# A change to a kernel

A Trainium2 kernel in raw Bass. Each change is traced through the code before it is run; then its result is given, and at the end why.

## The inputs

From the reference program:

~~~python
kernel_name = 'mk_adj_resnorm_d1_adj_256_2a7fae'
_drawn_inputs = setup_inputs
def setup_inputs(seed: int = 0):
    np.random.seed(seed)
    _w = jnp.asarray
    def _rec_inputs():
        import jax
        import jax.numpy as jnp
        _gk = jax.random.key(seed)
        x = -0.0005207 + 1.001 * jax.random.normal(jax.random.fold_in(_gk, 1), (8, 2048, 256), jnp.float32)
        _w = (1.0 + jnp.arange(2048, dtype=jnp.float32)) ** -0.5
        _w = _w / _w.mean()
        _pij = jnp.clip(0.0078125 * _w[:, None] * _w[None, :], 0.0, 1.0)
        _a = jax.random.uniform(jax.random.fold_in(_gk, 2), (8, 2048, 2048)) < _pij
        adj = _a.astype(jnp.int32)
        return x, adj
    x, adj = _rec_inputs()
    def _L0_gnn_setup():
        import jax, jax.numpy as jnp
        import numpy as np
        B, N, D = (8, 1024, 256)
        H, HO = (4, 64)
        T = 5
        NEG = -1000000000.0
        EPS = 1e-06
        key = jax.random.key(seed)
        ks = jax.random.split(key, 6)
        nodes_embed = jax.random.normal(ks[0], (B, N, D), dtype=jnp.float32)
        node_adj = jax.random.randint(ks[1], (B, N, N), 0, T + 1)
        W = jax.random.normal(ks[2], (H, D, HO), dtype=jnp.float32) * (1.0 / np.sqrt(D))
        a_src = jax.random.normal(ks[3], (H, T, HO), dtype=jnp.float32) * 0.1
        a_dst = jax.random.normal(ks[4], (H, T, HO), dtype=jnp.float32) * 0.1
        bias = jnp.zeros((H, HO), dtype=jnp.float32)
        ln_gamma = jnp.ones((H, HO), dtype=jnp.float32)
        ln_beta = jnp.zeros((H, HO), dtype=jnp.float32)
        return {'nodes_embed': nodes_embed, 'node_adj': node_adj, 'W': W, 'a_src': a_src, 'a_dst': a_dst, 'bias': bias, 'ln_gamma': ln_gamma, 'ln_beta': ln_beta}
    _L0_gnn_all = _L0_gnn_setup()
    _L0_gnn_in = {k: v for k, v in _L0_gnn_all.items() if k in ('W', 'a_src', 'a_dst', 'bias', 'ln_gamma', 'ln_beta', )}
    del _L0_gnn_all
    return {
        "x": x,
        "adj": adj,
        "L0_gnn_W": _L0_gnn_in["W"],
        "L0_gnn_a_src": _L0_gnn_in["a_src"],
        "L0_gnn_a_dst": _L0_gnn_in["a_dst"],
        "L0_gnn_bias": _L0_gnn_in["bias"],
        "L0_gnn_ln_gamma": _L0_gnn_in["ln_gamma"],
        "L0_gnn_ln_beta": _L0_gnn_in["ln_beta"],
    }
def setup_inputs(seed=0):
    import zlib
    import numpy as np
    out = dict(_drawn_inputs(seed))
    spreads = {'L0_gnn_bias': (0.0, 0.1), 'L0_gnn_ln_gamma': (1.0, 0.2), 'L0_gnn_ln_beta': (0.0, 0.1)}
    factors = {}
    for name, (base, spread) in spreads.items():
        noise = np.random.default_rng([zlib.crc32(name.encode()), seed]).standard_normal(out[name].shape)
        drawn = base * np.exp(spread * noise) if base else spread * noise
        out[name] = jnp.asarray(drawn.astype(out[name].dtype))
    for name, factor in factors.items():
        out[name] = (out[name] * factor).astype(out[name].dtype)
    return out
~~~

## The kernel

This version passes the check below. Parts that the changes do not touch are left out, as marked.

~~~python
import numpy as np
from contextlib import ExitStack
import concourse.bass as bass
from concourse import mybir
F32 = mybir.dt.float32
F16 = mybir.dt.float16
BF16 = mybir.dt.bfloat16
F8 = mybir.dt.float8e4
I8 = mybir.dt.int8
U32 = mybir.dt.uint32
I32 = mybir.dt.int32
ALU = mybir.AluOpType
ACT = mybir.ActivationFunctionType
AX = mybir.AxisListType
P = 128
EDGE4 = 0x20202020
NOT_ONE4 = 0xFEFEFEFE
BIG = 2.0 ** 100
QUANTUM = 1.5 * 2.0 ** -40
SCALE = 4096.0
TINY = 2.0 ** -90
SLOPE = 0.01
EPS_HEAD = 1e-6
EPS_OUT = 1e-5
NEG = -1e9
SPAN_LIMIT = 11.0
LOW_LIMIT = 60.0
SIZE_LIMIT = 1e6
H_LIMIT = 15.9
DVE_QUARTERS = (0, 1)
DVE_STEPS = 79
POOL_STEPS = 84
UNIT_STEPS = 28
OUT_STEPS = 4
class Steps:
    def __init__(self, sem):
        self.sem, self.base, self.n = sem, 0, 0
    def rebase(self, base):
        self.base, self.n = base, 0
    def mark(self, ins):
        ins.then_inc(self.sem, 1)
        self.n += 1
        return self.base + self.n
    def after(self, eng, value):
        eng.wait_ge(self.sem, value)
    def chain(self, eng, ins):
        self.after(eng, self.mark(ins))
def wait(eng, sem, value):
    if isinstance(value, int) and value <= 0:
        return
    eng.wait_ge(sem, value)
def adj_resnorm(nc, *tensors):
    with nc.sbuf_tensor("flag", [1, 1], I32) as flag:
        fast_pass(nc, flag, *tensors)
        general_pass(nc, flag, *tensors)
def fast_pass(nc, flag, x, adj, w, a_src, a_dst, bias, gamma, beta, out):
    NB, N, D = x.shape
    H, _, HO = w.shape
    assert (N, D, H, HO) == (2048, 256, 4, 64)
    KB = D // P
    Q = N // 512
    TILES = N // P
    HALF = N // 2
    UNITS = 2 * H
    HT = HALF // P
    E1 = HO + 1
    EX = HO + 2
    WE = H * EX
    ctx = ExitStack()
    with ctx:
        def sb(name, shape, dt):
            return ctx.enter_context(nc.sbuf_tensor(name, shape, dt))
        def psum(name, shape):
            return ctx.enter_context(nc.psum_tensor(name, shape, F32))
        def sem(name):
            return ctx.enter_context(nc.semaphore(name))
# ... lines 77 to 101 left out
        rowf = [sb(f"rowf{i}", [P, H, TILES], F32) for i in range(2)]
        pm = sb("pm", [P, 16], F32)
        mx = sb("mx", [16, 1], F32)
        mmb = sb("mmb", [P, 16], F32)
# ... lines 106 to 128 left out
        rows_d = nc.dram_tensor("score_rows", [NB, 2 * H, N], F32).ap()
        mx_d = nc.dram_tensor("score_bounds", [NB, 16], F32).ap()
# ... lines 131 to 151 left out
        mx_done = sem("mx_done")
        row_done = sem("row_done")
        dd_done = sem("dd_done")
        exp_done = sem("exp_done")
        bx_done = sem("bx_done")
        d_done = sem("d_done")
        xtot_done = sem("xtot_done")
        x_prep = sem("x_prep")
        fin1 = sem("fin1")
        fin2 = sem("fin2")
        var1 = sem("var1")
        std1 = sem("std1")
        ln1 = sem("ln1")
        res = sem("res")
        var2 = sem("var2")
        std2 = sem("std2")
        y_done = sem("y_done")
        v_step = sem("v_step")
        p_step = sem("p_step")
        v_cmp = sem("v_cmp")
        hs_done = sem("hs_done")
        scale_done = sem("scale_done")
        settled_at = sem("settled_at")
        flag_in = sem("flag_in")
        flag_sum = sem("flag_sum")
        flag_set = sem("flag_set")
        TP_W, TP_X0, TP_PM0, TP_M0, TP_START, TP_BATCH = 0, 4, 12, 18, 28, 30
        TP_AT = {0: ["m5"], 1: ["m6", "x0"], 2: ["m7", "x1", "x2"], 3: ["x3", "m8"], 4: ["pm", "m9"],
                 5: ["m10"], 6: ["m11"], 7: ["m12"]}
        body_use, at = {}, 0
        for k in range(UNITS):
            for what in TP_AT[k]:
                body_use[what] = at
                at += 6 if what == "pm" else 2
        assert at == TP_BATCH
        def tp_at(b, what, last=False):
            return b * TP_BATCH + (TP_START + body_use[what] - (2 if last and what == "m7" else 0))
        def row_chunk(b, m, s):
            return one(adj, b)[512 * (m // 2):512 * (m // 2) + 512, :].rearrange("(p c) j -> p c j", c=4)[:, 2 * (m % 2) + s, :]
        def one(t, b):
            if isinstance(b, int):
                return t[b]
            return t[bass.ds(b, 1)].rearrange("o n d -> (o n) d")
        def nodes(t, b, q):
            return one(t, b)[512 * q:512 * q + 512, :].rearrange("(p c) d -> p c d", c=4)
        def words(t):
            return t[:].rearrange("p q i c -> p q (i c)").bitcast(U32)
        def loop_batches(eng, steps, per_batch, batch):
            batch(0, 0, True, NB == 1)
            base = steps.base + steps.n if steps else 0
            pairs = (NB - 2) // 2
            assert NB % 2 == 0
            if pairs:
                with eng.Fori(0, pairs) as j:
                    for i in range(2):
                        if steps:
                            steps.rebase((2 * j + i) * per_batch + base)
                        batch(2 * j + (1 + i), (1 + i) % 2, False, False)
                        assert not steps or steps.n == per_batch, steps.n
                if steps:
                    steps.rebase(base + (NB - 2) * per_batch)
            batch(NB - 1, (NB - 1) % 2, False, True)
        def settled(eng):
            eng.sem_inc(settled_at, 1)
        block = ctx.enter_context(nc.Block())
        @block.sync
        def _(sp):
            def load_x(b, j, last_use):
                wait(sp, tp_full, last_use)
                sp.dma_start(xs[:], nodes(x, b, j)).then_inc(x_in, 16)
            def load_scores(b, k, n):
                half, h = k // H, k % H
                wait(sp, u_done, 4 * (n - 1))
                wait(sp, gl_done, 4 * (n - 1))
                src = one(rows_d, b)[2 * h:2 * h + 1, half * HALF:(half + 1) * HALF]
                sp.dma_start(sB[k % 2][:], src.to_broadcast([P, HALF])).then_inc(sB_in[k % 2], 16)
            def bounds_and_rows(b, nb):
                sp.wait_ge(mx_done, nb + 1)
                dst = one_mx(b)
                sp.dma_start(dst.rearrange("o m -> m o"), mx[:]).then_inc(mx_out, 16)
                sp.wait_ge(mx_out, 16 * nb + 16)
                sp.dma_start(mmb[:], one_mx(b).to_broadcast([P, 16])).then_inc(mx_in, 16)
                for r in range(2):
                    sp.wait_ge(row_done, 2 * nb + r + 1)
                    sp.dma_start(one(rows_d, b)[:, r * HALF:(r + 1) * HALF],
                                 rowb[r].rearrange("p k i -> p (k i)")).then_inc(rows_out, 16)
                sp.wait_ge(rows_out, 32 * nb + 32)
            def one_mx(b):
                return mx_d[b:b + 1] if isinstance(b, int) else mx_d[bass.ds(b, 1)]
            def load_res(b, half, n):
                for g in range(2):
                    wait(sp, y_out, 16 * n)
                    sp.dma_start(xr[:, 4 * g:4 * g + 4, :], nodes(x, b, 2 * half + g)).then_inc(xr_in, 16)
            def store_res(b, half, n):
                sp.wait_ge(y_done, n + 1)
                for g in range(2):
                    sp.dma_start(nodes(out, b, 2 * half + g), xr[:, 4 * g:4 * g + 4, :]).then_inc(y_out, 16)
            for kb in range(KB):
                sp.dma_start(We[:, kb, :, 0:HO], w[:, kb * P:(kb + 1) * P, :].rearrange("h p e -> p h e")
                             ).then_inc(const_in, 16)
            sp.dma_start(aa[0:H, :], a_src[:, 0, :]).then_inc(const_in, 16)
            sp.dma_start(aa[H:2 * H, :], a_dst[:, 0, :]).then_inc(const_in, 16)
            for dst, src in ((gammaB[:], gamma), (betaB[:], beta), (biasB[:].rearrange("p h e -> p (h e)"), bias)):
                sp.dma_start(dst, src.rearrange("(o h) e -> o (h e)", o=1).to_broadcast([P, D])).then_inc(const_in, 16)
            load_x(0, 0, 0)
            for j in range(1, Q):
                load_x(0, j, TP_X0 + 2 * j)
            bounds_and_rows(0, 0)
            load_scores(0, 0, 0)
            load_scores(0, 1, 1)
            def batch(b, par, first, last):
                for k in range(UNITS):
                    n = UNITS * b + k
                    if k == 0 and not first:
                        store_res(b - 1, 0, 2 * b - 2)
                        load_res(b - 1, 1, 4 * b - 2)
                    if k == 3 and not first:
                        store_res(b - 1, 1, 2 * b - 1)
                    if k == 4:
                        load_res(b, 0, 4 * b)
                    if not last and k in (0, 2, 3):
                        for j in {0: (0,), 2: (1, 2), 3: (3,)}[k]:
                            load_x(b + 1, j, tp_at(b, f"x{j - 1}") + 2 if j else (TP_X0 + 8 if first else tp_at(b - 1, "x3") + 2))
                    if not last and k == 4:
                        bounds_and_rows(b + 1, b + 1)
                    if k + 2 < UNITS:
                        load_scores(b, k + 2, n + 2)
                    elif not last:
                        load_scores(b + 1, k + 2 - UNITS, n + 2)
            loop_batches(sp, None, 0, batch)
            store_res(NB - 1, 0, 2 * NB - 2)
            load_res(NB - 1, 1, 4 * NB - 2)
            store_res(NB - 1, 1, 2 * NB - 1)
            sp.wait_ge(y_out, 16 * 4 * NB)
        @block.gpsimd
        def _(pool):
            ps = Steps(p_step)
            def load_adj(b, m, taken):
                for i in range(2):
                    wait(pool, tp_free, taken - 1 + i)
                    pool.dma_start(stage[i][:], row_chunk(b, m, i)).then_inc(adj_in[i], 16)
            def prep_operands(b, par, h, branches=(0, 1)):
                if 0 in branches:
                    pool.wait_ge(bx_done, b + 1)
                    pool.wait_ge(rows_out, 32 * b + 32)
                    wait(pool, acc_full, 4 * (UNITS * b + h - 3))
                    pool.wait_ge(hs_done, b + 1)
                    settled(pool)
                    ps.chain(pool, nc.gpsimd.tensor_scalar(hs[:, h, :], hsN[:, h, :], 1.0, 0.0, ALU.mult, ALU.add))
                G8 = TILES // 2
                for j in branches:
                    for g in range(2):
# ... lines 304 to 317 left out
            def combine(b, par, n, k, g):
                half, h = k // H, k % H
                t0 = half * HT + 4 * g
                if (k, g) == (0, 0):
                    pool.wait_ge(exp_done, 3 * b + 3)
                pool.wait_ge(acc_free, 4 * n + 2 * g + 2)
                a = accS[g][:].rearrange("p t (j s e) -> p t j s e", j=2, s=2)
                hi, lower = a[:, :, :, 0, :], a[:, :, 1, 0, :]
                ps.chain(pool, nc.gpsimd.tensor_tensor(hi, hi, a[:, :, :, 1, :], ALU.add))
                ps.chain(pool, nc.gpsimd.tensor_tensor(
                    lower, lower, rowf[par][:, h, t0:t0 + 4].unsqueeze(2).to_broadcast([P, 4, E1]), ALU.mult))
                nc.gpsimd.tensor_tensor(a[:, :, 0, 0, :], a[:, :, 0, 0, :], lower, ALU.add).then_inc(fin1, 1)
                pool.wait_ge(fin1, 2 * n + g + 1)
            def bc(t):
                return t[:].unsqueeze(1).to_broadcast([P, HT, D])
            def residual_in(n):
                pool.wait_ge(xr_in, 32 * n + 32)
                ps.chain(pool, nc.gpsimd.tensor_tensor(xr[:], xr[:], bc(betaB), ALU.add))
            def residual(par, half, n):
                v = hx[par][:, half * HT:(half + 1) * HT, :, 0:HO]
                g = gammaB[:].rearrange("p (h e) -> p h e", h=H).unsqueeze(1).to_broadcast([P, HT, H, HO])
                pool.wait_ge(ln1, n + 1)
                ps.chain(pool, nc.gpsimd.tensor_tensor(v, v, g, ALU.mult))
                y = xr[:].rearrange("p t (h e) -> p t h e", h=H)
                nc.gpsimd.tensor_tensor(y, y, v, ALU.add).then_inc(res, 1)
                pool.wait_ge(res, n + 1)
            ps.chain(pool, nc.gpsimd.memset(ident[:], 0.0))
            load_adj(0, 0, 0)
            nc.gpsimd.affine_select(out=ident[:], in_=ident[:], compare_op=ALU.not_equal, fill=1.0,
                                    base=0, pattern=[[-1, P]], channel_multiplier=1).then_inc(made, 1)
            for m in range(1, 3):
                load_adj(0, m, TP_M0 + 2 * m)
            pool.wait_ge(const_in, 16 * 7)
            prep_operands(0, 0, 0)
            for m in range(3, 6):
                load_adj(0, m, TP_M0 + 2 * m)
            prep_operands(0, 0, 1)
            prep_operands(0, 0, 2, (0,))
            def batch(b, par, first, last):
                for k in range(UNITS):
                    n = UNITS * b + k
                    if k == 0 and not first:
                        load_adj(b, 5, tp_at(b - 1, "m12") + 2)
                    elif k in (1, 2):
                        load_adj(b, k + 5, tp_at(b, f"m{k + 4}") + 2)
                    elif k > 2 and not last:
                        load_adj(b + 1, k - 3, tp_at(b, f"m{k + 4}") + 2)
                    before = {0: (b, par, 2, (1,)), 1: (b, par, 3, (1,))}.get(k)
                    after = {0: [(b, par, 3, (0,))]}.get(k, [])
                    if k in (6, 7) and not last:
                        before = (b + 1, 1 - par, k - 6, (1 if k == 6 else 0,))
                    if k == 5 and not last:
                        after = [(b + 1, 1 - par, 0, (0,))]
                    if k == 7 and not last:
                        after = [(b + 1, 1 - par, 1, (1,)), (b + 1, 1 - par, 2, (0,))]
                    if k == 0 and not first:
                        combine(b - 1, 1 - par, n - 1, UNITS - 1, 1)
                    elif k > 0:
                        combine(b, par, n - 1, k - 1, 1)
                    if before:
                        prep_operands(*before)
                    combine(b, par, n, k, 0)
                    if k == 1 and not first:
                        residual_in(2 * b - 1)
                        residual(1 - par, 1, 2 * b - 1)
                    if k == 4:
                        residual_in(2 * b)
                    if k == 6:
                        residual(par, 0, 2 * b)
                    for operands in after:
                        prep_operands(*operands)
            loop_batches(pool, ps, POOL_STEPS, batch)
            combine(NB - 1, (NB - 1) % 2, UNITS * NB - 1, UNITS - 1, 1)
            residual_in(2 * NB - 1)
            residual((NB - 1) % 2, 1, 2 * NB - 1)
        @block.scalar
        def _(act):
            def compare(b, k, n, q):
                h = k % H
                if q == 0:
                    act.wait_ge(d_done, b + 1)
                    act.wait_ge(sB_in[k % 2], n_half(b, k) * 16 + 16)
                wait(act, gl_done, 4 * n + q - 1)
                settled(act)
                for c in range(3 if q in DVE_QUARTERS else 4):
                    last = nc.scalar.activation(Us[q % 2][:, :, c], sB[k % 2][:], ACT.Relu,
                                                bias=dpos[:, h, 4 * q + c:4 * q + c + 1], scale=BIG, saturate=False)
                last.then_inc(u_done, 1)
            def n_half(b, k):
                return (UNITS // 2) * b + k // 2
            def take(n, p):
                act.wait_ge(acc_full, 4 * n + p + 1)
                if p % 2 == 0:
                    wait(act, fin2, 2 * n + p // 2 - 1)
                b0 = 2 * p % 4
                nc.scalar.copy(accS[p // 2][:, b0:b0 + 2, :], acc[:, b0:b0 + 2, 0:4 * E1]).then_inc(acc_free, 1)
            def take_h(b, par, t):
                v = TILES * b + t
                if t % (TILES // 2) == 0:
                    wait(act, res, 2 * b - (3 if t == 0 else 2))
                act.wait_ge(h_full, v + 1)
                nc.scalar.copy(hx[par][:, t, :, :].rearrange("p h e -> p (h e)"), hp[:, t % 2, 0:WE]).then_inc(h_out, 1)
# ... lines 420 to 425 left out
            def deviation(n, src, dst, src_sem, dst_sem):
                act.wait_ge(src_sem, n + 1)
                nc.scalar.activation(dst, src, ACT.Sqrt).then_inc(dst_sem, 1)
# ... lines 429 to 433 left out
            def stat(which):
                return (vv[:], rs2[:], var2, std2) if which else (lnA[:, 3, :], rs1[:], var1, std1)
            def batch(b, par, first, last):
                for k in range(UNITS):
                    n = UNITS * b + k
                    for q in range(5):
                        if q < 4 and k + 1 < UNITS:
                            compare(b, k + 1, n + 1, q)
                        elif q < 4 and not last:
                            compare(b + 1, 0, n + 1, q)
                        if q > 0:
                            take(n, q - 1)
                        projected = {(2, 1): 0, (2, 3): 1, (3, 1): 2, (4, 1): 3}.get((k, q))
                        if projected is not None and not last:
                            for c in range(4):
                                take_h(b + 1, 1 - par, 4 * projected + c)
                        if q == 2 and not last and k == 5:
                            factors(b + 1, 1 - par)
                    if k in (0, 2) and not first:
                        deviation(2 * b - 1, *stat(k))
                    if k in (4, 7):
                        deviation(2 * b, *stat(k - 4))
            loop_batches(act, None, 0, batch)
            deviation(2 * NB - 1, *stat(0))
            deviation(2 * NB - 1, *stat(1))
        @block.tensor
        def _(pe):
            def tp_bank(u):
                wait(pe, tp_free, u - 1)
            def turn_x(b, j, u):
                pe.wait_ge(x_in, 16 * (Q * b + j) + 16)
                for kb in range(KB):
                    tp_bank(u + kb)
                    for c in range(4):
                        last = nc.tensor.transpose(tp[:, kb, c * P:(c + 1) * P], xs[:, c, kb * P:(kb + 1) * P], ident[:])
                    last.then_inc(tp_full, 1)
            def project(b, j, u):
                pe.wait_ge(tp_free, u + 2)
                for c in range(4):
                    v = TILES * b + 4 * j + c
                    wait(pe, h_out, v - 1)
                    for kb in range(KB):
                        last = nc.tensor.matmul(hp[:, c % 2, 0:WE], xT[:, kb, c * P:(c + 1) * P],
                                                We[:, kb, :, :].rearrange("p h e -> p (h e)"),
                                                start=(kb == 0), stop=(kb == KB - 1))
                    last.then_inc(h_full, 1)
            def turn_scores(b, u):
                pe.wait_ge(pm_done, b + 1)
                tp_bank(u)
                nc.tensor.transpose(tp[0:16, 0, 0:P], pm[:], ident[:]).then_inc(tp_full, 1)
                pe.wait_ge(sd_done, b + 1)
                for r in range(4):
                    tp_bank(u + 1 + r)
                    for c in range(4):
                        last = nc.tensor.transpose(tp[0:8, (1 + r) % 2, c * P:(c + 1) * P],
                                                   sd[:, 4 * r + c, :, :].rearrange("p h s -> p (h s)"), ident[:])
                    last.then_inc(tp_full, 1)
                pe.wait_ge(xtot_done, b + 1)
                tp_bank(u + 5)
                for kb in range(KB):
                    last = nc.tensor.matmul(tp[:, 1, 0:WE], xtot[:, kb:kb + 1].to_broadcast([P, P]),
                                            We[:, kb, :, :].rearrange("p h e -> p (h e)"),
                                            start=(kb == 0), stop=(kb == KB - 1))
                last.then_inc(tp_full, 1)
            def turn_adj(b, m, u):
                for i in range(2):
                    pe.wait_ge(adj_in[i], 16 * (8 * b + m) + 16)
                    tp_bank(u + i)
                    for q in range(Q):
                        last = nc.tensor.transpose(tp[:, i, q * P:(q + 1) * P],
                                                   stage[i][:, 512 * q:512 * q + 512].bitcast(F32), ident[:])
                    last.then_inc(tp_full, 1)
            def sums(n, k, t):
                h, buf, bank = k % H, k % 2, t % 4
                for q in range(Q):
                    for c in range(4):
                        first = q == 0 and c == 0
                        nc.tensor.matmul(acc[:, bank, 0:2 * E1], Gm[buf][:, q, t * P:(t + 1) * P, c],
                                         Xh[h][:, 4 * q + c, 0:2 * E1], start=first, stop=False, skip_group_check=True)
                        last = nc.tensor.matmul(acc[:, bank, 2 * E1:4 * E1], Lm[buf][:, q, t * P:(t + 1) * P, c],
                                                Xh[h][:, 4 * q + c, 2 * E1:4 * E1], start=False,
                                                stop=(q == Q - 1 and c == 3), skip_group_check=True)
                        if first:
                            nc.tensor.matmul(acc[:, bank, 0:E1], ones[:], hs[:, h, :], start=False, stop=False,
                                             skip_group_check=True)
                return last
            pe.wait_ge(made, 1)
            pe.wait_ge(const_in, 16 * 7)
            for kb in range(KB):
                for h in range(H):
                    last = nc.tensor.transpose(tp[0:HO, kb, h * P:(h + 1) * P], We[:, kb, h, 0:HO], ident[:])
                last.then_inc(tp_full, 1)
            tp_bank(2)
            nc.tensor.transpose(tp[0:HO, 0, 0:8], aa[:], ident[0:8, 0:8]).then_inc(tp_full, 1)
            pe.wait_ge(tp_free, 3)
            tp_bank(3)
            for kb in range(KB):
                for h in range(H):
                    last = nc.tensor.matmul(tp[:, 1, 2 * (H * kb + h):2 * (H * kb + h) + 2], xT[0:HO, kb, h * P:(h + 1) * P],
                                            aT[:, h:h + H + 1:H], start=True, stop=True)
            last.then_inc(tp_full, 1)
            pe.wait_ge(tp_free, 4)
            for j in range(Q):
                turn_x(0, j, TP_X0 + 2 * j)
                project(0, j, TP_X0 + 2 * j)
            turn_scores(0, TP_PM0)
            pe.wait_ge(dset, 1)
            for chunk in range(5):
                turn_adj(0, chunk, TP_M0 + 2 * chunk)
            def batch(b, par, first, last):
                for k in range(UNITS):
                    n = UNITS * b + k
                    def beside(p):
                        chunk = k + 5
                        if chunk < 8 and p == (0 if k == 2 else 2):
                            turn_adj(b, chunk, tp_at(b, f"m{chunk}", last))
                        if not last:
                            turned = {(1, 3): 0, (2, 1): 1, (2, 3): 2, (3, 2): 3}.get((k, p))
                            projected = {(2, 0): 0, (2, 2): 1, (3, 0): 2, (4, 0): 3}.get((k, p))
                            if turned is not None:
                                turn_x(b + 1, turned, tp_at(b, f"x{turned}"))
                            if projected is not None:
                                project(b + 1, projected, tp_at(b, f"x{projected}"))
                        if k == 4 and p == 3 and not last:
                            turn_scores(b + 1, tp_at(b, "pm"))
                        if chunk >= 8 and p == (3 if k in (3, 4) else 2) and not last:
                            turn_adj(b + 1, chunk - 8, tp_at(b, f"m{chunk}"))
                    pe.wait_ge(gl_done, 4 * n + 4)
                    if k < H:
                        pe.wait_ge(x_prep, 4 * b + k + 1)
                    for p in range(HT // 2):
                        wait(pe, acc_free, 4 * n + p - 1)
                        settled(pe)
                        sums(n, k, 2 * p)
                        sums(n, k, 2 * p + 1).then_inc(acc_full, 1)
                        beside(p)
            loop_batches(pe, None, 0, batch)
            pe.wait_ge(flag_in, 1)
            nc.tensor.matmul(tp[0:1, 0, 0:1], guard[:, 0:1], guard[:, 1:2], start=True, stop=True).then_inc(flag_sum, 1)
        @block.vector
        def _(dve):
            vs = Steps(v_step)
            V = nc.vector
            def chain(ins):
                vs.chain(dve, ins)
            def n_half(b, k):
                return (UNITS // 2) * b + k // 2
            def take_x(b, j, u):
                wait(dve, h_full, TILES * b + 4 * j)
                if j == 0:
                    wait(dve, x_prep, H * b)
                for kb in range(KB):
                    dve.wait_ge(tp_full, u + kb + 1)
                    V.tensor_scalar(xT[:, kb, :], tp[:, kb, :], 1.0, None, ALU.mult, ALU.add,
                                    accum_out=xsum[:, kb, j:j + 1]).then_inc(tp_free, 1)
            def scores(b, par):
# ... lines 590 to 593 left out
                view = sd[:].rearrange("p t h s -> p (h s) t")
                V.tensor_reduce(pm[:, 0:8], view, AX.X, ALU.max)
                V.tensor_reduce(pm[:, 8:16], view, AX.X, ALU.min, negate=True).then_inc(pm_done, 1)
                V.tensor_reduce(xtot[:], xsum[:], AX.X, ALU.add).then_inc(xtot_done, 1)
            def feature_guard(par):
                chain(V.tensor_reduce(guard[:, 2:3], hx[par][:, :, :, 0:HO], AX.XYZ, ALU.max, apply_absolute_value=True))
                chain(V.tensor_tensor(viol[:, 3:4], viol[:, 3:4], guard[:, 2:3], ALU.max))
            def bounds(u):
                dve.wait_ge(tp_full, u + 1)
                V.tensor_reduce(mx[:], tp[0:16, 0, 0:P], AX.X, ALU.max).then_inc(tp_free, 1)
                dve.wait_ge(tp_free, u + 1)
                dve.sem_inc(mx_done, 1)
            def rows(b, u):
                wait(dve, h_full, TILES * b + TILES)
                for r in range(4):
                    dve.wait_ge(tp_full, u + 2 + r)
                    V.tensor_copy(rowb[r // 2][:, r % 2, :], tp[0:8, (1 + r) % 2, :]).then_inc(tp_free, 1)
                    if r % 2:
                        dve.wait_ge(tp_free, u + 2 + r)
                        dve.sem_inc(row_done, 1)
            def mean_parts(b, u):
                dve.wait_ge(tp_full, u + 6)
                V.tensor_scalar(hf[:, :, 0:HO], tp[:, 1, 0:WE].rearrange("p (h e) -> p h e", h=H)[:, :, 0:HO], TINY,
                                None, ALU.mult).then_inc(tp_free, 1)
                dve.wait_ge(tp_free, u + 6)
                chain(V.memset(hf[:, :, HO:E1], N * TINY))
                chain(V.tensor_copy(hpart[:, 0], hf[:]))
                chain(V.tensor_tensor(hf[:], hf[:], hpart[:, 0], ALU.subtract))
                chain(V.tensor_copy(hpart[:, 1], hf[:]))
                chain(V.tensor_tensor(hpart[:, 2], hf[:], hpart[:, 1], ALU.subtract))
                wait(dve, x_prep, H * b)
                chain(V.tensor_scalar(hsN[:], hpart[:, 0], ident[:, 0:1], None, ALU.mult))
                chain(V.scalar_tensor_tensor(hsN[:], hpart[:, 1], ident[:, 1:2], hsN[:], ALU.mult, ALU.add))
                V.scalar_tensor_tensor(hsN[:], hpart[:, 2], ident[:, 2:3], hsN[:], ALU.mult, ALU.add
                                       ).then_inc(hs_done, 1)
# ... lines 629 to 642 left out
            def factors_out(b):
                dve.wait_ge(exp_done, 3 * b + 2)
                V.tensor_scalar(Bx[:], Bx[:], SCALE, None, ALU.mult).then_inc(bx_done, 1)
# ... lines 646 to 651 left out
            def take_adj(b, m, u, n_gl):
                half = m // 4
                wait(dve, gl_done, n_gl)
                for i in range(2):
                    dve.wait_ge(adj_in[i], 16 * (8 * b + m) + 16)
                    wait(dve, tp_free, u + i)
                    V.tensor_tensor(seen[:], seen[:], stage[i][:].bitcast(U32), ALU.bitwise_or)
                    at = (2 * (m % 4) + i) * P
                    dve.wait_ge(tp_full, u + i + 1)
                    V.tensor_scalar(Mt[half][:, :, at:at + P], tp[:, i, :].rearrange("p (q i) -> p q i", q=Q).bitcast(U32),
                                    5, EDGE4, ALU.logical_shift_left, ALU.bitwise_and).then_inc(tp_free, 1)
# ... lines 663 to 671 left out
            def masks(k, n, q, tp_done):
                half, buf = k // H, k % 2
                if q == 0:
                    wait(dve, acc_full, 4 * (n - 1))
                    wait(dve, tp_free, tp_done)
                if q in DVE_QUARTERS:
                    dve.wait_ge(v_cmp, len(DVE_QUARTERS) * n + DVE_QUARTERS.index(q) + 1)
                dve.wait_ge(u_done, 4 * n + q + 1)
                u = Us[q % 2][:].rearrange("p i c -> p (i c)").bitcast(U32)
                V.tensor_tensor(words(Gm[buf])[:, q], u, Mt[half][:, q], ALU.bitwise_and)
                V.scalar_tensor_tensor(words(Lm[buf])[:, q], u, 0xFFFFFFFF, Mt[half][:, q], ALU.bitwise_xor,
                                       ALU.bitwise_and).then_inc(gl_done, 1)
            def finish(par, n, k, g):
                half, h = k // H, k % H
                dve.wait_ge(fin1, 2 * n + g + 1)
                chain(V.reciprocal(rdn[:, g, :], accS[g][:, :, HO]))
                num = accS[g][:, :, 0:HO]
                chain(V.tensor_tensor(num, num, rdn[:, g, :].unsqueeze(2).to_broadcast([P, 4, HO]), ALU.mult))
                chain(V.tensor_tensor(num, num, biasB[:, h, :].unsqueeze(1).to_broadcast([P, 4, HO]), ALU.add))
                dst = hx[par][:, half * HT + 4 * g:half * HT + 4 * g + 4, h, 0:HO]
                V.scalar_tensor_tensor(dst, num, 0.0, dst, ALU.max, ALU.add).then_inc(fin2, 1)
            def head_stats(par, half, n):
                dve.wait_ge(fin2, 8 * n + 8)
                wait(dve, std1, n)
                wait(dve, ln1, n)
                for i in range(HT * H):
                    last = V.bn_stats(st[:, i, :], hx[par][:, half * HT + i // H, i % H, 0:HO])
                chain(last)
                V.tensor_tensor(lnA[:, 1, :], st[:, :, 1], st[:, :, 4], ALU.subtract)
                V.tensor_tensor(lnA[:, 2, :], st[:, :, 2], st[:, :, 5], ALU.add)
                chain(V.tensor_tensor(lnA[:, 0, :], st[:, :, 1], st[:, :, 4], ALU.add))
                V.tensor_scalar(lnA[:, 4, :], lnA[:, 0, :], 0.5, None, ALU.mult)
                chain(V.tensor_tensor(lnA[:, 1, :], lnA[:, 1, :], lnA[:, 1, :], ALU.mult))
                chain(V.scalar_tensor_tensor(lnA[:, 2, :], lnA[:, 1, :], HO / 4.0, lnA[:, 2, :], ALU.mult, ALU.add))
                V.tensor_scalar(lnA[:, 3, :], lnA[:, 2, :], 1.0 / HO, EPS_HEAD, ALU.mult, ALU.add).then_inc(var1, 1)
            def head_apply(par, half, n):
                v = hx[par][:, half * HT:(half + 1) * HT, :, 0:HO]
                bc = lambda t: t.rearrange("p (t h) -> p t h", h=H).unsqueeze(3).to_broadcast([P, HT, H, HO])
                dve.wait_ge(var1, n + 1)
                chain(V.tensor_tensor(v, v, bc(lnA[:, 4, :]), ALU.subtract))
                dve.wait_ge(std1, n + 1)
                chain(V.reciprocal(rs1[:], rs1[:]))
                V.tensor_tensor(v, v, bc(rs1[:]), ALU.mult).then_inc(ln1, 1)
            def out_stats(n):
                dve.wait_ge(res, n + 1)
                wait(dve, std2, n)
                wait(dve, y_done, n)
                for t in range(HT):
                    last = V.bn_stats(st2[:, t, :], xr[:, t, :])
                chain(last)
                settled(dve)
                for t in range(HT):
                    last = V.bn_aggr(mv[:, t, :], st2[:, t, :])
                chain(last)
                V.tensor_scalar(vv[:], mv[:, :, 1], EPS_OUT, None, ALU.add).then_inc(var2, 1)
# ... lines 727 to 748 left out
            scores(0, 0)
            bounds(TP_PM0)
            rows(0, TP_PM0)
            mean_parts(0, TP_PM0)
            for chunk in range(2):
                take_adj(0, chunk, TP_M0 + 2 * chunk, 0)
            factors_in(0)
            feature_guard(0)
            operands_d(0)
            factors_out(0)
            for chunk in range(2, 4):
                take_adj(0, chunk, TP_M0 + 2 * chunk, 0)
            for q in range(4):
                compare(0, 0, 0, q)
                masks(0, 0, q, TP_M0 + 8)
            take_adj(0, 4, TP_M0 + 8, 0)
            def batch(b, par, first, last):
                for k in range(UNITS):
                    n = UNITS * b + k
                    ahead = (b, k + 1) if k + 1 < UNITS else (b + 1, 0)
                    make = k + 1 < UNITS or not last
                    tp_done = tp_at(b, "m7", last) + 2 if ahead[1] == H else tp_at(b, "m11") + 2 if ahead[1] == 0 else 0
                    def cmp_(q):
                        if make:
                            compare(*ahead, n + 1, q)
                    def msk_(q):
                        if make:
                            masks(ahead[1], n + 1, q, tp_done)
                    def adj_():
                        chunk = k + 5
                        if chunk < 8:
                            take_adj(b, chunk, tp_at(b, f"m{chunk}", last), 4 * UNITS * b)
                        elif not last:
                            n_gl = 4 * UNITS * b + (4 * H if chunk < 12 else 4 * UNITS)
                            take_adj(b + 1, chunk - 8, tp_at(b, f"m{chunk}"), n_gl)
                    if k == 7 and not last:
                        operands_d(b + 1)
                    cmp_(0)
                    cmp_(1)
                    if k == 5 and not last:
                        factors_in(b + 1)
                    msk_(0)
                    if k > 0:
                        finish(par, n - 1, k - 1, 0)
                    elif not first:
                        finish(1 - par, n - 1, UNITS - 1, 0)
                    cmp_(2)
                    if k == 2:
                        adj_()
                    if k == 3 and not first:
                        out_apply(2 * b - 1)
                    if k == 0 and not first:
                        out_apply(2 * b - 2)
                    msk_(1)
                    cmp_(3)
                    if k > 0:
                        finish(par, n - 1, k - 1, 1)
                    elif not first:
                        finish(1 - par, n - 1, UNITS - 1, 1)
                    if k == 2 and not last:
                        take_x(b + 1, 1, tp_at(b, "x1"))
                    if k == 4 and not last:
                        scores(b + 1, 1 - par)
                    if k == 0 and not first:
                        head_stats(1 - par, 1, 2 * b - 1)
                    if k == 1 and not first:
                        head_apply(1 - par, 1, 2 * b - 1)
                    if k == 2 and not first:
                        out_stats(2 * b - 1)
                    msk_(2)
                    if k == 4:
                        head_stats(par, 0, 2 * b)
                    if k == 5:
                        head_apply(par, 0, 2 * b)
                    if k == 6 and not last:
                        feature_guard(1 - par)
                    if k == 7:
                        out_stats(2 * b)
                    if k == 5 and not last:
                        factors_out(b + 1)
                    if k not in (2, 3, 4):
                        adj_()
                    msk_(3)
                    if k in (1, 2, 3) and not last:
                        j = {1: 0, 2: 2, 3: 3}[k]
                        take_x(b + 1, j, tp_at(b, f"x{j}"))
                    if k == 4 and not last:
                        u = tp_at(b, "pm")
                        bounds(u)
                        rows(b + 1, u)
                        mean_parts(b + 1, u)
                    if k in (3, 4):
                        adj_()
            loop_batches(dve, vs, DVE_STEPS, batch)
            par = (NB - 1) % 2
            finish(par, UNITS * NB - 1, UNITS - 1, 0)
            finish(par, UNITS * NB - 1, UNITS - 1, 1)
            out_apply(2 * NB - 2)
            head_stats(par, 1, 2 * NB - 1)
            head_apply(par, 1, 2 * NB - 1)
            out_stats(2 * NB - 1)
            out_apply(2 * NB - 1)
            chain(V.tensor_scalar(seen[:], seen[:], NOT_ONE4, None, ALU.bitwise_and))
            chain(V.tensor_reduce(guard[:, 3:4], seen[:], AX.X, ALU.max))
            chain(V.tensor_scalar(guard[:, 3:4], guard[:, 3:4], 0.0, None, ALU.is_gt))
            for i, limit in enumerate((SPAN_LIMIT, LOW_LIMIT, SIZE_LIMIT, H_LIMIT)):
                last = V.tensor_scalar(viol[:, i:i + 1], viol[:, i:i + 1], limit, None, ALU.is_gt)
            chain(last)
            chain(V.tensor_reduce(guard[:, 0:1], viol[:], AX.X, ALU.max))
            V.tensor_tensor(guard[:, 0:1], guard[:, 0:1], guard[:, 3:4], ALU.max).then_inc(flag_in, 1)
            dve.wait_ge(flag_sum, 1)
            V.tensor_copy(flag[:], tp[0:1, 0, 0:1]).then_inc(flag_set, 1)
def general_pass(nc, flag, x, adj, w, a_src, a_dst, bias, gamma, beta, out):
    NB, N, D = x.shape
    H, _, HO = w.shape
    TY = a_src.shape[1]
    KB = D // P
    TILES = N // P
    ES = 2 * TY
    SC = H * ES
    ctx = ExitStack()
    with ctx:
        def sb(name, shape, dt=F32):
            return ctx.enter_context(nc.sbuf_tensor("g_" + name, shape, dt))
        def psum(name, shape):
            return ctx.enter_context(nc.psum_tensor("g_" + name, shape, F32))
        def sem(name):
            return ctx.enter_context(nc.semaphore("g_" + name))
        hx = sb("hx", [P, TILES, H, HO])
        ho = sb("ho", [P, TILES, D])
        sc = sb("sc", [P, TILES, SC])
        rows = sb("rows", [SC, N])
        dB = sb("dB", [P, TY, N])
        adjI = sb("adjI", [P, N], I32)
# ... lines 883 to 911 left out
        rows_d = nc.dram_tensor("all_score_rows", [SC, N], F32).ap()
# ... lines 913 to 935 left out
        def settled(eng):
            eng.sem_inc(settled_at, 1)
        def tile_of(t, b, r):
            return t.rearrange("b n d -> (b n) d")[bass.ds(b * N + r * P, P)]
        def units(eng, b, unit):
            for h in range(H):
                with eng.Fori(0, TILES) as r:
                    unit(b * (H * TILES) + (r + h * TILES), h, r)
        block = ctx.enter_context(nc.Block())
        @block.sync
        def _(sp):
            with sp.If(sp.value_load(flag[0:1, 0:1]) != 0):
# ... lines 948 to 958 left out
                with sp.Fori(0, NB) as b:
# ... lines 960 to 964 left out
                    sp.wait_ge(h_taken, (b + 1) * TILES + 1)
                    sp.dma_start(rows_d, rows[:]).then_inc(rows_out, 16)
                    sp.wait_ge(rows_out, (b + 1) * 16)
                    sp.sem_inc(rows_free, 1)
# ... lines 969 to 997 left out
                def rstd(index, src_sem, dst_sem):
                    pool.wait_ge(src_sem, index + 1)
                    nc.gpsimd.tensor_tensor(rs[:], vv[:], mhalf[:], ALU.pow).then_inc(dst_sem, 1)
# ... lines 1001 to 1035 left out
                def project(v):
                    pe.wait_ge(x_in, (v + 1) * 16)
                    for kb in range(KB):
                        last = nc.tensor.transpose(tr[:, 0, kb * P:(kb + 1) * P], xin[:, kb * P:(kb + 1) * P], ident[:])
                    last.then_inc(x_turned, 1)
                    pe.wait_ge(xT_done, v + 1)
                    for kb in range(KB):
                        flags = dict(start=(kb == 0), stop=(kb == KB - 1))
                        nc.tensor.matmul(pr[:, 0, 0:D], xT[:, kb], Wf[:, kb].rearrange("p h e -> p (h e)"), **flags)
                    for kb in range(KB):
                        flags = dict(start=(kb == 0), stop=(kb == KB - 1))
                        nc.tensor.matmul(pr[:, 1, 0:SC], xT[:, kb], Ws[:, kb], **flags)
                    for kb in range(KB):
                        flags = dict(start=(kb == 0), stop=(kb == KB - 1))
                        last = nc.tensor.matmul(ao[0:SC, 0:P], Ws[:, kb], xT[:, kb], **flags)
                    last.then_inc(h_full, 1)
# ... lines 1052 to 1068 left out
        def _(dve):
            V = nc.vector
            with dve.If(dve.value_load(flag[0:1, 0:1]) != 0):
# ... lines 1072 to 1085 left out
                def unit(s, u, h, r):
# ... lines 1087 to 1090 left out
                    for t in range(TY):
                        to = wt if t == 0 else part
                        s.chain(dve, V.tensor_scalar(part[:], dB[:, t, :], es[:, t:t + 1], None, ALU.add))
                        s.chain(dve, V.scalar_tensor_tensor(to[:], adjF[:], t + 1.0, part[:], ALU.is_equal, ALU.mult))
# ... lines 1095 to 1112 left out
                with dve.Fori(0, NB) as b:
                    dve.wait_ge(rows_free, b + 1)
                    settled(dve)
                    with dve.Fori(0, TILES) as t:
# ... lines 1117 to 1122 left out
                        V.tensor_copy(sc[:, bass.ds(t, 1)], pr[:, 1:2, 0:SC])
                        V.tensor_copy(rows[:, bass.ds(t * P, P)], ao[0:SC, 0:P]).then_inc(h_taken, 1)
                    dve.wait_ge(h_taken, (b + 1) * TILES + 1)
                    for h in range(H):
# ... lines 1127 to 1144 left out
_INS = ["x", "adj", "L0_gnn_W", "L0_gnn_a_src", "L0_gnn_a_dst", "L0_gnn_bias", "L0_gnn_ln_gamma", "L0_gnn_ln_beta"]
def kernel(**inputs):
# ... lines 1147 to 1152 left out
    for name in _INS:
        a = _np.ascontiguousarray(inputs[name])
        arrays[f"in_{name}_dram"] = a
        args.append(nc.dram_tensor(f"in_{name}_dram", a.shape, _mybir.dt.from_np(a.dtype), kind="ExternalInput").ap())
    out = nc.dram_tensor("out_0_dram", inputs["x"].shape, _mybir.dt.float32, kind="ExternalOutput").ap()
# ... lines 1158 to 1161 left out
~~~

## The check

Each version is built for the chip and then run in the instruction-level simulator with its race detector on. The run must end, and the outputs must be finite and agree with the reference within bounds. A version can fail by a data race, a semaphore race, a deadlock, NaN or inf, wrong values, a read of memory that it has not written, or a refusal by the build. The simulator fills memory that was never written with NaN and refuses most reads of bytes that still belong to an earlier tile.

## Change 1, to the kernel above

~~~diff
--- before.py
+++ after.py
@@ -176,8 +176,8 @@
         flag_sum = sem("flag_sum")
         flag_set = sem("flag_set")
         TP_W, TP_X0, TP_PM0, TP_M0, TP_START, TP_BATCH = 0, 4, 12, 18, 28, 30
-        TP_AT = {0: ["m5"], 1: ["m6", "x0"], 2: ["m7", "x1", "x2"], 3: ["x3", "m8"], 4: ["pm", "m9"],
-                 5: ["m10"], 6: ["m11"], 7: ["m12"]}
+        TP_AT = {0: ["m5"], 1: ["m6", "x0"], 2: ["m7", "x1", "x2"], 3: ["x3", "m8"], 4: ["pm"],
+                 5: ["m9", "m10"], 6: ["m11"], 7: ["m12"]}
         body_use, at = {}, 0
         for k in range(UNITS):
             for what in TP_AT[k]:
@@ -225,12 +225,13 @@
                 wait(sp, gl_done, 4 * (n - 1))
                 src = one(rows_d, b)[2 * h:2 * h + 1, half * HALF:(half + 1) * HALF]
                 sp.dma_start(sB[k % 2][:], src.to_broadcast([P, HALF])).then_inc(sB_in[k % 2], 16)
-            def bounds_and_rows(b, nb):
+            def pass_bounds(b, nb):
                 sp.wait_ge(mx_done, nb + 1)
                 dst = one_mx(b)
                 sp.dma_start(dst.rearrange("o m -> m o"), mx[:]).then_inc(mx_out, 16)
                 sp.wait_ge(mx_out, 16 * nb + 16)
                 sp.dma_start(mmb[:], one_mx(b).to_broadcast([P, 16])).then_inc(mx_in, 16)
+            def pass_rows(b, nb):
                 for r in range(2):
                     sp.wait_ge(row_done, 2 * nb + r + 1)
                     sp.dma_start(one(rows_d, b)[:, r * HALF:(r + 1) * HALF],
@@ -256,7 +257,8 @@
             load_x(0, 0, 0)
             for j in range(1, Q):
                 load_x(0, j, TP_X0 + 2 * j)
-            bounds_and_rows(0, 0)
+            pass_bounds(0, 0)
+            pass_rows(0, 0)
             load_scores(0, 0, 0)
             load_scores(0, 1, 1)
             def batch(b, par, first, last):
@@ -272,8 +274,9 @@
                     if not last and k in (0, 2, 3):
                         for j in {0: (0,), 2: (1, 2), 3: (3,)}[k]:
                             load_x(b + 1, j, tp_at(b, f"x{j - 1}") + 2 if j else (TP_X0 + 8 if first else tp_at(b - 1, "x3") + 2))
-                    if not last and k == 4:
-                        bounds_and_rows(b + 1, b + 1)
+                    if not last and k == 5:
+                        pass_bounds(b + 1, b + 1)
+                        pass_rows(b + 1, b + 1)
                     if k + 2 < UNITS:
                         load_scores(b, k + 2, n + 2)
                     elif not last:
@@ -358,9 +361,9 @@
                     n = UNITS * b + k
                     if k == 0 and not first:
                         load_adj(b, 5, tp_at(b - 1, "m12") + 2)
-                    elif k in (1, 2):
-                        load_adj(b, k + 5, tp_at(b, f"m{k + 4}") + 2)
-                    elif k > 2 and not last:
+                    elif k == 1:
+                        load_adj(b, 6, tp_at(b, "m5") + 2)
+                    elif k > 2 and k != 5 and not last:
                         load_adj(b + 1, k - 3, tp_at(b, f"m{k + 4}") + 2)
                     before = {0: (b, par, 2, (1,)), 1: (b, par, 3, (1,))}.get(k)
                     after = {0: [(b, par, 3, (0,))]}.get(k, [])
@@ -379,9 +382,14 @@
                     combine(b, par, n, k, 0)
                     if k == 1 and not first:
                         residual_in(2 * b - 1)
+                    if k == 1:
+                        load_adj(b, 7, tp_at(b, "m6") + 2)
+                    if k == 1 and not first:
                         residual(1 - par, 1, 2 * b - 1)
                     if k == 4:
                         residual_in(2 * b)
+                    if k == 5 and not last:
+                        load_adj(b + 1, 2, tp_at(b, "m9") + 2)
                     if k == 6:
                         residual(par, 0, 2 * b)
                     for operands in after:
@@ -477,10 +485,11 @@
                                                 We[:, kb, :, :].rearrange("p h e -> p (h e)"),
                                                 start=(kb == 0), stop=(kb == KB - 1))
                     last.then_inc(h_full, 1)
-            def turn_scores(b, u):
+            def turn_bounds(b, u):
                 pe.wait_ge(pm_done, b + 1)
                 tp_bank(u)
                 nc.tensor.transpose(tp[0:16, 0, 0:P], pm[:], ident[:]).then_inc(tp_full, 1)
+            def turn_scores(b, u):
                 pe.wait_ge(sd_done, b + 1)
                 for r in range(4):
                     tp_bank(u + 1 + r)
@@ -536,6 +545,7 @@
             for j in range(Q):
                 turn_x(0, j, TP_X0 + 2 * j)
                 project(0, j, TP_X0 + 2 * j)
+            turn_bounds(0, TP_PM0)
             turn_scores(0, TP_PM0)
             pe.wait_ge(dset, 1)
             for chunk in range(5):
@@ -555,8 +565,11 @@
                             if projected is not None:
                                 project(b + 1, projected, tp_at(b, f"x{projected}"))
                         if k == 4 and p == 3 and not last:
+                            turn_bounds(b + 1, tp_at(b, "pm"))
+                        if k == 5 and p == 0 and not last:
                             turn_scores(b + 1, tp_at(b, "pm"))
-                        if chunk >= 8 and p == (3 if k in (3, 4) else 2) and not last:
+                            turn_adj(b + 1, 1, tp_at(b, "m9"))
+                        if chunk >= 8 and k != 4 and p == (3 if k in (3, 5) else 2) and not last:
                             turn_adj(b + 1, chunk - 8, tp_at(b, f"m{chunk}"))
                     pe.wait_ge(gl_done, 4 * n + 4)
                     if k < H:
@@ -774,8 +787,7 @@
                     def msk_(q):
                         if make:
                             masks(ahead[1], n + 1, q, tp_done)
-                    def adj_():
-                        chunk = k + 5
+                    def adj_(chunk=k + 5):
                         if chunk < 8:
                             take_adj(b, chunk, tp_at(b, f"m{chunk}", last), 4 * UNITS * b)
                         elif not last:
@@ -793,6 +805,10 @@
                     elif not first:
                         finish(1 - par, n - 1, UNITS - 1, 0)
                     cmp_(2)
+                    if k == 5 and not last:
+                        rows(b + 1, tp_at(b, "pm"))
+                        mean_parts(b + 1, tp_at(b, "pm"))
+                        adj_(9)
                     if k == 2:
                         adj_()
                     if k == 3 and not first:
@@ -818,26 +834,23 @@
                     msk_(2)
                     if k == 4:
                         head_stats(par, 0, 2 * b)
-                    if k == 5:
+                    if k == 6:
                         head_apply(par, 0, 2 * b)
-                    if k == 6 and not last:
-                        feature_guard(1 - par)
                     if k == 7:
                         out_stats(2 * b)
+                    if k == 7 and not last:
+                        feature_guard(1 - par)
                     if k == 5 and not last:
                         factors_out(b + 1)
-                    if k not in (2, 3, 4):
+                    if k in (0, 1, 6, 7):
                         adj_()
                     msk_(3)
                     if k in (1, 2, 3) and not last:
                         j = {1: 0, 2: 2, 3: 3}[k]
                         take_x(b + 1, j, tp_at(b, f"x{j}"))
                     if k == 4 and not last:
-                        u = tp_at(b, "pm")
-                        bounds(u)
-                        rows(b + 1, u)
-                        mean_parts(b + 1, u)
-                    if k in (3, 4):
+                        bounds(tp_at(b, "pm"))
+                    if k in (3, 5):
                         adj_()
             loop_batches(dve, vs, DVE_STEPS, batch)
             par = (NB - 1) % 2
~~~

### Trace

1. Hunks in order.
 - `TP_AT`: "m9" moves from key 4 to key 5.
 - SP: `bounds_and_rows` splits into `pass_bounds` (mx, mmb, mx_out, mx_in) and `pass_rows` (rowb, rows_d, rows_out). The prologue calls both; the batch calls move from k=4 to k=5.
 - Pool: `load_adj(b,7)` moves from the top of k=2 to k=1 after `residual_in`. `load_adj(b+1,2)` moves to after `combine` at k=5.
 - PE: `turn_scores` splits. `turn_bounds` stays at k=4 p=3; the rest plus chunk m9 goes to k=5 p=0; m10 goes to k=5 p=3.
 - DVE: `rows`, `mean_parts`, `adj_(9)` move to k=5 after `cmp_(2)`. `head_apply(par,0,2b)` moves from k=5 to k=6, `feature_guard` from k=6 to k=7, m10's take to the end of k=5.

2. Slot numbers. Running `body_use`: m5=0, m6=2, x0=4, m7=6, x1=8, x2=10, x3=12, m8=14, pm=16 (six slots), m9=22, m10=24, m11=26, m12=28, total 30. The sequence is unchanged, so `assert at == TP_BATCH` holds.
 PE issue order is m8 (k=3 p=3), pm slot 16 (k=4 p=3), slots 17 to 21 then m9 22, 23 (k=5 p=0), m10 (k=5 p=3), m11 (k=6), m12 (k=7). `k != 4` removes the old m9 call, so nothing is turned twice.
 DVE take order is m8 (end k=3), bounds (end k=4), rows, mean_parts, m9, m10 (k=5), m11, m12. `k in (0,1,6,7)`, `k == 2` and `k in (3,5)` cover each chunk once. The orders agree.

3. PSUM banks of `tp`. pm is at 28+16+30b, even, so bank 0. Slot u+1 (bank 1) waits `tp_free` u; slot u+2 (bank 0) waits u+1, which `bounds` gives. The xtot matmul at u+5 in bank 1 waits u+4. m9 in bank 0 at u+6 waits u+5, after the fourth row copy; its second half in bank 1 waits u+6, which `mean_parts` gives. No bank is overwritten while read, and the column order inside each bank is as before.

4. Does k=5 deadlock between PE p=0 and DVE? Let n be the unit of k=5. PE beside(0) needs `rows` on DVE to free banks. Before `rows`, DVE runs:
 - `cmp_`: body left out, no guess.
 - `factors_in`, also left out; mmb presumably feeds it, and `pass_bounds` fills mmb after `mx_done`, incremented at the end of DVE k=4.
 - `masks` q=0, waiting `acc_full` 4n (unit 4 complete) and `u_done` 4(n+1)+1, given by ACT at k=5 q=0, ahead of any take of unit 5.
 - `finish(n-1,...,0)`, waiting `fin1` from Pool k=4.
 None of these printed waits needs PE past p=0. `rows` waits `h_full` 16(b+1)+16, met by `project` 3 at k=4 p=0, and `tp_full` from PE. The loop is not closed.

5. Inside the rest of k=5, `mean_parts` waits `tp_full` u+6, and PE waits `xtot_done` from `scores` at DVE k=4. `adj_(9)` waits `adj_in` for chunk 1, issued by Pool at k=4 after m8 was taken at DVE k=3. PE then reaches p=1; ACT `take(n,1)` follows `compare(6,2)`, which needs `gl_done` 4(n+1)+1, already given by msk_(0). Pool's `combine(n,5,0)` needs `acc_free` 4n+2, so it proceeds, then `load_adj(b+1,2)` waits m9's `tp_free`, already on the way. PE turns m10 at p=3 and DVE takes it after msk_(3). Nothing in this chain waits on a later element of itself.

6. Could SP block? At k=4 it issues `load_scores(b,6)`, waiting units through 4. At k=5 `pass_bounds` waits the k=4 bounds and `pass_rows` waits `row_done` from DVE k=5. DVE's comparison of unit 6 uses sB[0] already requested at k=4, so it does not wait for rows. `load_scores(b,7)` follows and is needed only at k=6. `load_scores(b+1,0)` at k=6 comes after `sp.wait_ge(rows_out, 32 * nb + 32)`, so rows_d is complete; the Trainium skill's DMA page says only the full completion count shows that data has landed, and that is the count waited on.

7. Reuse of rowb, mx, mmb, xtot, hsN. rowb is rewritten in `rows` without a `rows_out` wait there; DVE's `take_x` j=0 at k=1 waits `x_prep` 4(b+1), behind Pool's `rows_out` wait, which orders it. xtot and sd are next written by `scores` at k=4 of the following batch, after `rows` and `mean_parts` observed PE's `tp_full`. hsN keeps `wait(dve, x_prep, H * b)`. mmb is refilled only after the next `mx_done`, which `bounds` raises behind its wait on the `tp_free` of its own `tensor_reduce`, issued on DVE after the last factors.

8. Pool at k=1. `load_adj(b,7, tp_at(b,"m6")+2)` waits m6's slots. DVE takes m6 at k=1 after `finish(n-1,0,1)` and `head_apply`. Does DVE need Pool beyond this load? The finish needs `combine(n-1,0,1)`, issued at the top of Pool k=1. `head_apply` needs ACT's std1 from k=0. PE turns m6 at p=2 from `load_adj(b,6)`, issued at the top of Pool k=1. `residual(1-par,1,...)`, now behind the load, feeds only `out_stats` at DVE k=2. No cycle. In the last batch only m7 shifts by 2; the m6 count is unaffected, and the call has no `not last` guard, so m7 is still loaded. In batch 0 the same call follows `combine`.

9. The stage buffers: each load waits `taken - 1 + i`, meaning the transposed slot was copied by DVE. DVE's `seen` read comes before that copy on the same queue, and PE's reading precedes `tp_full`. One load per `adj_in[i]` is in flight, so no two increments mix. Mt[0] rewriting by m9 waits `gl_done` 32b+16, units 0 to 3 done.

10. `head_apply` at k=6: var1 and std1 of 2b come from k=4. Pool's `residual(par,0,2b)` at k=6 waits `ln1`; it stands after `combine(n,6,0)`, and DVE reaches `head_apply` after `finish(n-1,5,1)`, whose Pool work is earlier. `out_stats(2b)` at k=7 waits that `res`. lnA and rs1 are next written at k=0 of the next batch, where `head_stats` waits `std1` and `ln1`. `feature_guard` at k=7 reads hx[1-par] features written at ACT k=2 to 4; the next in-place change of that buffer is `finish` at k=1 of the next batch, on the same engine and behind the wait that `chain` puts after the read.

11. Step counts: each moved block stays inside the same batch under the same `not last` condition, so DVE keeps 79 and Pool 84 chained steps. No operand, shape or allocation is new.

12. Weighing. No printed fault. The riskiest change is the k=5 handoff, where PE's `turn_scores` and DVE's `rows` run in lockstep while `factors_in` precedes them; the `mx_done` increment at k=4 and SP's `pass_bounds` ahead of `pass_rows` close it, unless unseen `factors_in` waits on rows. The forecast is a pass.

Verdict before the run: it passes the check (chance of passing: 86 in 100).

### Result

The version passed the check.

## Why change 1 passed

A near version deadlocked:

~~~text
DeadlockException: Deadlock detected!
simulate(): machine quiescent with 24 timeline(s) still parked — deadlock:
  core 0 I-104: parked on SemWait { wait: SyncWait { sync_type: semaphore, id: 124, ant_name: Some("row_done"), wait_mode: sem_ge_imm, wait_value: Some(3), wait_reg: None }, receive_overhead_ns: 0 }
  core 0 I-15059: parked on SemWait { wait: SyncWait { sync_type: semaphore, id: 104, ant_name: Some("sB_in0"), wait_mode: sem_ge_imm, wait_value: Some(64), wait_reg: None }, receive_overhead_ns: 11 }
[cut]
~~~

From that version to this one:

~~~diff
--- before.py
+++ after.py
@@ -226,5 +226,5 @@
                 src = one(rows_d, b)[2 * h:2 * h + 1, half * HALF:(half + 1) * HALF]
                 sp.dma_start(sB[k % 2][:], src.to_broadcast([P, HALF])).then_inc(sB_in[k % 2], 16)
-            def bounds_and_rows(b, nb):
+            def pass_bounds(b, nb):
                 sp.wait_ge(mx_done, nb + 1)
                 dst = one_mx(b)
@@ -232,4 +232,5 @@
                 sp.wait_ge(mx_out, 16 * nb + 16)
                 sp.dma_start(mmb[:], one_mx(b).to_broadcast([P, 16])).then_inc(mx_in, 16)
+            def pass_rows(b, nb):
                 for r in range(2):
                     sp.wait_ge(row_done, 2 * nb + r + 1)
@@ -257,5 +258,6 @@
             for j in range(1, Q):
                 load_x(0, j, TP_X0 + 2 * j)
-            bounds_and_rows(0, 0)
+            pass_bounds(0, 0)
+            pass_rows(0, 0)
             load_scores(0, 0, 0)
             load_scores(0, 1, 1)
@@ -273,6 +275,7 @@
                         for j in {0: (0,), 2: (1, 2), 3: (3,)}[k]:
                             load_x(b + 1, j, tp_at(b, f"x{j - 1}") + 2 if j else (TP_X0 + 8 if first else tp_at(b - 1, "x3") + 2))
-                    if not last and k == 4:
-                        bounds_and_rows(b + 1, b + 1)
+                    if not last and k == 5:
+                        pass_bounds(b + 1, b + 1)
+                        pass_rows(b + 1, b + 1)
                     if k + 2 < UNITS:
                         load_scores(b, k + 2, n + 2)
~~~

The easiest place to break was SP's position among the k=5 handoffs. DVE now runs `rows(b + 1, tp_at(b, "pm"))` only at k=5, after `msk_(0)`, and that mask waits on `u_done` from ACT's comparison of unit 6. ACT needs `sB_in[0]` first, and the load that raises it is `load_scores(b, k + 2, n + 2)` at SP's k=4.

In the near version SP called `bounds_and_rows(b + 1, b + 1)` at k=4, ahead of that load. Its message fits batch 0: `row_done` at 3 is 2·1+0+1, the rows of batch 1, and `sB_in0` at 64 is 3·16+16, the scores of unit 6. The cycle is SP on DVE's rows, and DVE, like ACT, on a load queued behind SP's wait, which the comparison of unit 6 needs. The two ends are printed, without their engines' names; since the list is cut, the DVE link is read from the code.

Here `if not last and k == 5:` places `pass_bounds` and `pass_rows` after unit 6's load. At k=5 only unit 7's load stands behind them, and ACT asks for it at k=6. The deciding rule comes from the code: SP runs its waits and loads in program order, so a load that the awaited producer needs must stand before the wait. The simulator pass settles nothing about a chip.

The trace in hindsight. The forecast was right. Step 6 decided it: unit 6's scores are requested at k=4, before `pass_rows` waits.

Step 2 is loose in "cover each chunk once": the three conditions it quotes cover seven chunks, and `adj_(9)` takes the eighth.

Step 8 is false in "feeds only `out_stats` at DVE k=2". ACT's `take_h` also waits on `res`: for batch b+1 at t=8 it needs 2(b+1)-2 = 2b, which that residual supplies. This need comes at k=3, so no cycle follows.

Step 12 is incomplete in "SP's `pass_bounds` ahead of `pass_rows` close it". The near version had that same order inside `bounds_and_rows` and deadlocked; the place after `load_scores(b,6)` closes it.

The pass settles the doubt whether left-out `factors_in` waits on rows: no such wait blocked the run. Step 7's mmb order rested on left-out lines.

To carry over. When a producer moves later on one engine, check every in-order queue that waits on it for loads behind that wait which the producer itself needs, directly or through another engine.
